# A change to a kernel

A Trainium2 kernel in raw Bass. Each change is traced through the code before it is run; then its result is given, and at the end why.

## The inputs

The reference program's inputs, by name, type and shape:

~~~text
x: float32 [8192, 128]
adj: float32 [8192, 8192]
L0_gnn_gcn_w: float32 [128, 128]
L0_gnn_gcn_b: float32 [128]
L0_gnn_ln_g: float32 [128]
L0_gnn_ln_b: float32 [128]
L0_gnn_w_in: float32 [128, 512]
L0_gnn_conv_w: float32 [256, 4]
L0_gnn_conv_b: float32 [256]
L0_gnn_w_xp: float32 [256, 40]
L0_gnn_w_dt: float32 [8, 256]
L0_gnn_b_dt: float32 [256]
L0_gnn_A_log: float32 [256, 16]
L0_gnn_D_skip: float32 [256]
L0_gnn_w_out: float32 [256, 128]
L0_ffn_W_ih: float32 [512, 128]
L0_ffn_W_hh: float32 [512, 128]
L0_ffn_b_ih: float32 [512]
L0_ffn_b_hh: float32 [512]
L0_ffn_W_lin: float32 [2, 128]
L0_ffn_b_lin: float32 [2]
L0_ffn_fw_att: float32 [1, 128]
L0_ffn_bw_att: float32 [1, 128]
~~~

## The kernel

This version passes the check below. Parts that the changes do not touch are left out, as marked.

~~~python
from contextlib import ExitStack
import numpy as np
import concourse.bass as bass
from concourse import mybir
N = 8192
D = 128
P = 128
CH = 512
NC = N // CH
BLK = N // P
PB = 4
PIECES = BLK // PB
RING = 4
XG = 16
GB = BLK // XG
DIRECT = NC - 3
DI = 256
HV = DI // P
DS = 16
TAPS = 4
HALO = TAPS - 1
DR = 8
BC = 2 * DS
XPW = 3 * BC + DR
SEG = 32
WARM = 32
NSEG = N // SEG
SPC = CH // SEG
HS = NSEG // 2
BG = 2
EPS = 1e-5
TOL = 2.0 ** -21
LN_EXP = "natural_log_exp_and_others"
PARTS = 3
WSIZE = dict(gcn=D, w_in=2 * DI, w_xp=HV * XPW, w_dt=DI, w_out=HV * D, w_ih=4 * D, w_hh=4 * D)
# ... lines 36 to 39 left out
WTOT = _o
VSIZE = dict(gcn_b=1, ln_g=1, ln_b=1, conv_b=HV, conv_w=HV * TAPS, b_dt=HV, d_skip=HV, fw=1, bw=1,
             a_log=HV * DS, w_lin=2, b_lin=2)
VOFF, _o = {}, 0
for _n, _s in VSIZE.items():
    VOFF[_n] = _o
    _o += _s
VTOT = _o
SHARED = [("gcn", 0.5, "pre"), ("cen", 1, "pre"), ("var", 2, "pre"), ("xc0", 4, "pre"), ("xc1", 4.5, "pre"),
          ("z0", 5.5, "pre"), ("z1", 6.5, "pre"), ("dbc", 9, "pre"), ("dt0", 10, "pre"), ("dt1", 10.5, "pre"),
          ("out", 11.5, "post"), ("pcen", 12.5, "post"), ("pvar", 13.5, "post")]
LATE = 4
O_SHARED = 9
POOL_HC = (1, 3, 8, 10)
C_LOAD = {0: 1, 2: 3, 6: 8, 8: 10}
PRE_STEPS = sum(s[2] == "pre" for s in SHARED)
POST_STEPS = sum(s[2] == "post" for s in SHARED)
def shared_index(step, k, pre, post):
    if isinstance(k, int):
        before = PRE_STEPS * (min(k, NC + 1) - 1) + POST_STEPS * max(0, k - 3)
    else:
        before = (PRE_STEPS + POST_STEPS) * k - (PRE_STEPS + 3 * POST_STEPS)
    names = [s[0] for s in SHARED if (pre and s[2] == "pre") or (post and s[2] == "post")]
    return before + names.index(step)
def drains(k):
    return isinstance(k, int) and k >= NC
def pvar_late(k):
    return 3 <= k < NC
def planned(k, s, stage):
    late = dict(pre=8, post=12)[stage]
    if not drains(k) or s < late:
        return s
    return None if s == late else s - 1
def wait(eng, sem, value):
    if not (isinstance(value, int) and value <= 0):
        eng.wait_ge(sem, value)
def hc_count(cs, n, on_pool):
    per = len(POOL_HC) if on_pool else DS - len(POOL_HC)
    if isinstance(cs, int) and cs >= NC - 2:
        assert on_pool
        return per * (NC - 2) + DS * (cs - (NC - 2)) + n + 1
    return per * cs + sum((m in POOL_HC) == on_pool for m in range(n + 1))
def late_row(cs, n):
    return DS * (cs - (NC - 2)) + n
def build(nc, adj_t, x_rows, x_t, weights, vectors, lstm_bias, out_t):
    F32, BF, I32 = mybir.dt.float32, mybir.dt.bfloat16, mybir.dt.int32
    ALU, ACT, AX = mybir.AluOpType, mybir.ActivationFunctionType, mybir.AxisListType
    x1_dram = nc.dram_tensor("x1_scratch", (NC, P, CH), F32, kind="Internal").ap()
    c_dram = nc.dram_tensor("c_scratch", (NC, DS, CH), F32, kind="Internal").ap()
    xl_dram = nc.dram_tensor("xl_scratch", (NC, P, CH), F32, kind="Internal").ap()
    ctx = ExitStack()
    with ctx:
        def sb(name, shape, dt=F32):
            return ctx.enter_context(nc.sbuf_tensor(name, shape, dt))
        def sem(name):
            return ctx.enter_context(nc.semaphore(name))
        xh = sb("xh", [P, (SEG + 1) * NSEG])
        xn = xh[:, 0:N].rearrange("p (b d) -> p b d", d=D)
        hs = xh[:, :].rearrange("p (t s) -> p t s", s=NSEG)
# ... lines 99 to 116 left out
        flag = sb("flag", [1, 1], I32)
        WORK = 29 * 1024 + 128
        work = sb("work", [P, WORK])
        at = [0]
        def carve(n):
            a = at[0]
            at[0] += n
            assert at[0] <= WORK, at[0]
            return work[:, a:a + n]
        def halves(ap):
            return ap.rearrange("p (h t) -> p h t", h=HV)
# ... lines 128 to 151 left out
        def by_token(ap):
            return ap.rearrange("p h (s t) -> p h s t", s=SPC)
        def by_step(ap):
            return ap.rearrange("p h (t s) -> p h s t", s=SPC)
# ... lines 156 to 159 left out
        final = carve(N).rearrange("p (c t) -> p c t", c=NC)
# ... lines 161 to 163 left out
        cum = [carve(NSEG) for _ in range(2)]
# ... lines 165 to 167 left out
        c_in = carve(NSEG)
        tg_c = carve(2 * NSEG)
        tg_c_half = tg_c.rearrange("p (k b s) -> p b k s", k=2, b=2)
        c_st = tg_c[:, NSEG:2 * NSEG]
# ... lines 172 to 176 left out
        alive = carve(1)
        passes = carve(1)
        wlin = carve(P)
        tie = carve(1)
        bw_total = carve(1)
        negfw = carve(1)
        fwbw = carve(1)
        inc = carve(1 + NSEG)
        assert at[0] <= pre_only
        k_seg = c_two[:, 0:NSEG]
        at[0] = pre_only
        o_in = [carve(N // BG).rearrange("p (c t) -> p c t", c=NC // BG) for _ in range(BG)]
        def by_chunk_seg(ap):
            return ap.rearrange("p (c s) -> p c s", s=SPC)
        def W(name, lo=0, hi=None):
            o = WOFF[name]
            return w_sb[:, o + lo:o + (WSIZE[name] if hi is None else hi)]
        def V(name, i=0):
            return v_sb[:, VOFF[name] + i:VOFF[name] + i + 1]
        bank = [ctx.enter_context(nc.psum_tensor(f"bank{i}", [P, CH], F32)) for i in range(8)]
        mixed, shared = bank[0], bank[2]
        da = [bank[1][:, :], bank[7][:, :]]
        y_bank = [bank[0], bank[6]]
        ident = xh[:, CH:CH + P]
        c_late = [xh[:, (2 + i) * CH:(3 + i) * CH] for i in range(LATE)]
        b_bank = [bank[3], bank[4]]
        c_bank = [bank[5], bank[6]]
        cell_gates = [[bank[0], bank[1]], [bank[2], bank[3]]]
        out_gate = [bank[4], bank[5]]
        l_bank = [bank[6], bank[7]]
        count_ps = bank[6][:, NSEG:NSEG + 1]
        o_bank = [bank[2]] * O_SHARED + [bank[i] for i in (7, 1, 3, 7, 6, 7, 6)]
        def sems(names):
            return [sem(n) for n in names.split()]
        consts_in, bias_loaded = sems("consts_in bias_loaded")
        consts_ready, sel_ready, init_done, fold_ready = sems("consts_ready sel_ready init_done fold_ready")
        folded, w_ih_ready, xl_one, xl_last, ones_stored = sems("folded w_ih_ready xl_one xl_last ones_stored")
        o_made, o_saved, o_read, o_placed = sems("o_made o_saved o_read o_placed")
        x_in = [sem(f"x_in{i}") for i in range(XG)]
        adj_in = [sem(f"adj_in{i}") for i in range(RING)]
        xt_in = [sem(f"xt_in{i}") for i in range(2)]
# ... lines 218 to 230 left out
        rem_dt, sum_dt, dt_ready, dtu_ready = sems("rem_dt sum_dt dt_ready dtu_ready")
        b_ready, c_ready, da_ready, dbu_done = sems("b_ready c_ready da_ready dbu_done")
        scan_done, state_saved, hc_done, y_added = sems("scan_done state_saved hc_done y_added")
        y_summed, ident_ready = sems("y_summed ident_ready")
        skip_ready, y_skip, y_ready = sems("skip_ready y_skip y_ready")
        y_half_sum, y_half, last_hc = sems("y_half_sum y_half last_hc")
        x1_stored, psq_ready, prstd_ready = sems("x1_stored psq_ready prstd_ready")
        xl_ready, xl_stored, xls_in = sems("xl_ready xl_stored xls_in")
        lstm_init, guess_ready, gates_ready = sems("lstm_init guess_ready gates_ready")
        out_gate_ready, sg_ready, ig_fc_ready = sems("out_gate_ready sg_ready ig_fc_ready")
        cell_ready, tc_ready, hid_ready = sems("cell_ready tc_ready hid_ready")
        agree_ready, agree_sum, flag_ready = sems("agree_ready agree_sum flag_ready")
        flag_seen, check_step = sems("flag_seen check_step")
        logit_ready, wsel_ready, cum_ready, h2_ready = sems("logit_ready wsel_ready cum_ready h2_ready")
        a_ready, e_ready, fin_ready, inc_ready = sems("a_ready e_ready fin_ready inc_ready")
        total_ready, k_ready, x1_in, out_ready, out_done = sems("total_ready k_ready x1_in out_ready out_done")
        block = ctx.enter_context(nc.Block())
        def iterations(step):
            def flags(k):
                return k < NC, 1 <= k <= NC, 2 <= k <= NC + 1, 3 <= k <= NC + 2
            for k in range(NC + 3):
                step(k, k % 2, *flags(k))
        def wait_hc(eng, cs, n):
            if n < 0:
                cs, n = cs - 1, n + DS
            if isinstance(cs, int) and cs < 0:
                return
            if n in POOL_HC or (isinstance(cs, int) and cs >= NC - 2):
                eng.wait_ge(pool_hc_done, hc_count(cs, n, True))
            else:
                eng.wait_ge(hc_done, hc_count(cs, n, False))
        def make_xl(eng, ops, k):
            eng.wait_ge(prstd_ready, k - 2)
            if isinstance(k, int) and k - 3 >= DIRECT:
                dest = xls[:, k - 3, :]
                eng.wait_ge(adj_used, PIECES * NC)
            else:
                dest = xlc
                wait(eng, xl_stored, 16 * (k - 3))
            ops.tensor_tensor(out=dest, in0=xd, in1=prs, op=ALU.mult).then_inc(xl_ready, 1)
            if isinstance(k, int) and k - 3 >= DIRECT:
                eng.wait_ge(xl_ready, k - 2)
                ops.memset(xls[0:1, k - 3, :], 1.0).then_inc(xl_last if k == NC + 2 else xl_one, 1)
        @block.sync
        def _(sp):
            def load_x(g):
                cols = slice(g * GB * D, (g + 1) * GB * D)
                sp.dma_start(xh[:, cols], x_rows[:, cols]).then_inc(x_in[g], 16)
            load_x(0)
            def load_rows():
                sp.wait_ge(ones_stored, 16)
                sp.wait_ge(xl_stored, 16 * DIRECT)
                sp.dma_start(xls[:, 0:DIRECT, :], xl_dram[0:DIRECT].rearrange("c p t -> p c t")).then_inc(xls_in, 16)
            def step(k, par, adj, pre, scan, post):
                if k == 2:
                    sp.wait_ge(consts_ready, 1)
                    sp.dma_start(xl_dram[0:DIRECT, 0, :].rearrange("c (r d) -> c r d", d=P),
                                 ones_w[0:DIRECT, :].unsqueeze(1).broadcast_to([DIRECT, CH // P, P])).then_inc(ones_stored, 16)
                if post:
                    wait(sp, x1_stored, 16 * (k - 4))
                    sp.dma_start(xt[1 - par], x_t[k - 3]).then_inc(xt_in[1 - par], 16)
                if scan and drains(k):
                    if k == NC:
                        sp.wait_ge(adj_used, PIECES * NC)
                    sp.wait_ge(c_stored, 16 * (k - 1))
                    if k == NC + 1:
                        load_rows()
                    for n in range(DS if k == NC else DS - 1):
                        i = late_row(k - 2, n)
                        if i == LATE:
                            sp.wait_ge(xl_ready, NC - 3)
                            sp.dma_start(xl_dram[NC - 4, 1:P, :], xlc[1:P, :]).then_inc(xl_stored, 16)
                        if i >= LATE:
                            sp.wait_ge(pool_hc_done, len(POOL_HC) * (NC - 2) + i - LATE + 1)
                        sp.dma_start(c_late[i % LATE], c_dram[k - 2, n:n + 1, :].broadcast_to([P, CH])).then_inc(c_late_in[i % LATE], 16)
                if adj:
                    for j in range(PIECES):
                        r = j % RING
                        if j == 6 and not (isinstance(k, int) and k < 4):
                            sp.wait_ge(xl_ready, k - 3)
                            sp.dma_start(xl_dram[k - 4, 1:P, :], xlc[1:P, :]).then_inc(xl_stored, 16)
                        wait(sp, adj_used, PIECES * k + (j - RING + 1))
                        sp.dma_start(ring[:, r * PB * CH:(r + 1) * PB * CH],
                                     adj_t[k, :, j * PB * CH:(j + 1) * PB * CH]).then_inc(adj_in[r], 16)
                        if isinstance(k, int) and k == 0:
                            if j + 1 < XG:
                                load_x(j + 1)
                            if j == PIECES - 1:
                                sp.dma_start(w_sb[:, :], weights).then_inc(consts_in, 16)
                                sp.dma_start(v_sb[:, :], vectors).then_inc(consts_in, 16)
            iterations(step)
            sp.wait_ge(x1_stored, 16 * NC)
            sp.wait_ge(xl_ready, NC)
            sp.dma_start(x1_all, x1_dram.rearrange("c p t -> p c t")).then_inc(x1_in, 16)
            for i in range(NC):
                sp.wait_ge(out_ready, i + 1)
                sp.dma_start(out_t[i], final[:, i, :]).then_inc(out_done, 16)
            sp.wait_ge(out_done, 16 * NC)
        @block.tensor
        def _(pe):
            def fold_bias():
                pe.wait_ge(fold_ready, 6)
                pe.wait_ge(bias_loaded, 16)
                nc.tensor.matmul(shared[:, :], less_first[:, :], W("w_ih"), start=True, stop=False)
                nc.tensor.matmul(shared[:, :], first_row[:, :], bias_rows, start=False, stop=True).then_inc(folded, 1)
                pe.wait_ge(w_ih_ready, 1)
            def step(k, par, adj, pre, scan, post):
# ... lines 338 to 383 left out
                def spread(bank_, ready, row, n, rows=bc_parts[par]):
                    nc.tensor.matmul(bank_[n % 2][:, :], sel[:, row * P:(row + 1) * P],
                                     rows[:, :], start=True, stop=True).then_inc(ready, 1)
                def spread_c(n):
                    if drains(k):
                        pe.wait_ge(hc_done, hc_count(NC - 3, DS - 1, False))
                    elif n in POOL_HC:
                        return
                    elif n >= 2:
                        wait(pe, hc_done, hc_count(cs, n - 2, False))
                    elif not (isinstance(cs, int) and cs == 0):
                        pe.wait_ge(hc_done, hc_count(cs - 1, DS + n - 2, False))
                    spread(c_bank, c_ready, DS + n, 0 if drains(k) else n)
# ... lines 397 to 409 left out
                def mid_slot(s):
                    shared_steps(s, 0.5)
                    if not drains(k):
                        spread_b(s)
# ... lines 414 to 439 left out
                def shared_steps(s, part):
                    for name, slot, stage in SHARED:
                        now = planned(k, s, stage)
                        if now is not None and slot == now + part and (pre if stage == "pre" else post):
                            if name != "pvar" or not pvar_late(k):
                                shared_step(name)
# ... lines 446 to 500 left out
            def inputs(t, b):
                return xls[:, b * (NC // 2):(b + 1) * (NC // 2), bass.ds(t * SPC, SPC)]
            def input_part(t, tau_par, b, alone=False):
                for q in range(3):
                    last = nc.tensor.matmul(cell_gates[b][tau_par][:, q * HS:(q + 1) * HS], W("w_ih", q * D, (q + 1) * D),
                                            inputs(t, b), start=(q == 0), stop=alone and q == 2, skip_group_check=True)
                if alone:
                    last.then_inc(gates_ready, 1)
            def o_alone(t, b):
                nc.tensor.matmul(out_gate[b][:, 0:HS], W("w_ih", 3 * D, 4 * D), inputs(t, b), start=True,
                                 stop=True).then_inc(out_gate_ready, 1)
            def out_part(t, b, placed):
                pe.wait_ge(o_placed, placed)
                nc.tensor.matmul(out_gate[b][:, 0:HS], W("w_hh", 3 * D, 4 * D), hs[:, t, b * HS:(b + 1) * HS],
                                 start=False, stop=True, skip_group_check=True).then_inc(out_gate_ready, 1)
            def o_late(c):
                if c < NC - 1:
                    pe.wait_ge(xl_one, c - DIRECT + 1)
                pe.wait_ge(o_saved, c - 1)
                nc.tensor.matmul(o_bank[c][:, :], W("w_ih", 3 * D, 4 * D), xls[:, c, :], start=True, stop=True).then_inc(o_made, 1)
            def hidden_part(t, tau_par, b, done, first=False):
                if not first:
                    pe.wait_ge(hid_ready, done)
                for q in range(3):
                    last = nc.tensor.matmul(cell_gates[b][tau_par][:, q * HS:(q + 1) * HS], W("w_hh", q * D, (q + 1) * D),
                                            hs[:, t, b * HS:(b + 1) * HS],
                                            start=False, stop=(q == 2), skip_group_check=True)
                last.then_inc(gates_ready, 1)
                out_part(t, b, done)
            def logits(u, q, earlier):
                pe.wait_ge(wsel_ready, earlier + u + 1)
                nc.tensor.matmul(l_bank[q][:, 0:NSEG], wlin, hs[:, u + 1, :], start=True, stop=True).then_inc(logit_ready, 1)
            def two_steps(t, done, first, last_pair, from_zero=False, earlier=None):
                for e in range(2):
                    for b in range(2):
                        if not (from_zero and e == 0):
                            hidden_part(t + e, e, b, done + 2 * (t + e) + (b - 1), first and e == 0)
                        if earlier is not None and b == 1 and not (first and e == 0):
                            logits(t + (e - 1), 1 - e, earlier)
                        if not (last_pair and e == 1):
                            input_part(t + e + 1, 1 - e, b)
            def run_steps(begin, done, from_zero=False, earlier=None):
                two_steps(begin, done, True, False, from_zero, earlier)
                with pe.Fori(begin + 2, SEG - 3, 2) as t:
                    two_steps(t, done, False, False, False, earlier)
                two_steps(SEG - 2, done, False, True, False, earlier)
# ... lines 547 to 552 left out
                else:
                    pe.wait_ge(xl_one, NC - DIRECT - 1)
                    pe.wait_ge(xl_last, 1)
                    input_part(SEG - WARM, 0, b, True)
                    o_alone(SEG - WARM, b)
                    o_late(NC - 1)
            run_steps(SEG - WARM, -2 * (SEG - WARM), from_zero=True)
            for b in range(2):
                input_part(0, 0, b)
            pe.wait_ge(guess_ready, 1)
            with pe.While(lambda: pe.snap(go_on)):
                pn = pe.snap(pass_no)
                run_steps(0, 2 * SEG * pn + 2 * WARM, earlier=SEG * pn)
                pe.wait_ge(hid_ready, 2 * SEG * pn + 2 * (WARM + SEG))
                logits(SEG - 1, 1, SEG * pn)
                pe.wait_ge(agree_ready, pn + 1)
                nc.tensor.matmul(count_ps, ones_w[:, :], agree, start=True, stop=True).then_inc(agree_sum, 1)
                for b in range(2):
                    input_part(0, 0, b)
                pe.wait_ge(flag_ready, pn + 1)
                pe.sem_inc(flag_seen, 1)
                pe.reg_load(go_on, flag[0:1, 0:1])
# ... lines 575 to 597 left out
                def written(name):
                    act.wait_ge(shared_written, shared_index(name, k, pre, post) + 1)
# ... lines 600 to 616 left out
                    def tap(i, dest):
                        for h in range(HV):
                            if i == 0:
                                last = nc.scalar.activation(dest[:, h, :], xc[q][:, h, i:i + CH], ACT.Identity,
                                                            bias=V("conv_b", h), scale=V("conv_w", h * TAPS + i))
                            else:
                                last = nc.scalar.activation(dest[:, h, :], xc[q][:, h, i:i + CH], ACT.Copy,
                                                            scale=V("conv_w", h * TAPS + i))
                        last.then_inc(tap_ready, 1)
# ... lines 626 to 690 left out
                def post_deviation(k, pre, post, parts=(0, 1)):
                    i = shared_index("pvar", k, pre, post)
                    if 0 in parts:
                        act.wait_ge(shared_written, i + 1)
                        nc.scalar.activation(prs, shared[:, :], ACT.Ln, bias=eps[:, :]).then_inc(shared_read, 1)
                    if 1 in parts:
                        act.wait_ge(shared_read, i + 1)
                        nc.scalar.activation(prs, prs, ACT.Exp, scale=-0.5).then_inc(prstd_ready, 1)
                def save_o(c):
                    act.wait_ge(o_made, c + 1)
                    if c == 0:
                        act.wait_ge(dtu_ready, NC)
                        act.wait_ge(c_stored, 16 * NC)
                    nc.scalar.activation(o_in[c // (NC // BG)][:, c % (NC // BG), :], o_bank[c][:, :], ACT.Copy).then_inc(o_saved, 1)
                def load_c(n):
                    i = POOL_HC.index(n)
                    b = (len(POOL_HC) * par + i) % 2
                    act.wait_ge(c_stored, 16 * (cs + 1))
                    wait(act, pool_hc_done, hc_count(cs, n, True) - 2)
                    act.dma_start(c_rows[b], c_dram[cs, n:n + 1, :].broadcast_to([P, CH])).then_inc(c_row_in[b], 16)
                def save_state(c, n):
                    act.wait_ge(scan_done, HV * DS * c + HV * (n + 1))
                    nc.scalar.activation(hstate[:, HV * n:HV * n + HV], hb[n % 2][:, :, CH - 1],
                                         ACT.Copy).then_inc(state_saved, 1)
# ... lines 715 to 756 left out
            def save_o_late(c):
                act.wait_ge(o_made, c + 1)
                nc.scalar.activation(o_in[1][:, c - NC // BG, :], o_bank[c][:, :], ACT.Copy).then_inc(o_saved, 1)
            def place_o(t, b):
                nc.scalar.activation(out_gate[b][:, 0:HS], o_in[b][:, :, bass.ds(t * SPC, SPC)], ACT.Copy).then_inc(o_placed, 1)
            def cell_step(t, e, done, following, opening=False):
                for b in range(2):
                    act.wait_ge(gates_ready, done + b + 1)
                    g = cell_gates[b][e]
                    nc.scalar.activation(tg_c_half[:, b, 0, :], g[:, 2 * HS:3 * HS], ACT.Tanh)
                    nc.scalar.activation(g[:, 0:2 * HS], g[:, 0:2 * HS], ACT.Sigmoid).then_inc(sg_ready, 1)
                    act.wait_ge(out_gate_ready, done + b + 1)
                    nc.scalar.activation(sg[b], out_gate[b][:, 0:HS], ACT.Sigmoid).then_inc(o_read, 1)
                    if opening:
                        if b == 1:
                            save_o_late(NC - 2)
                            save_o_late(NC - 1)
                        act.wait_ge(o_saved, NC // BG if b == 0 else NC)
                    act.wait_ge(o_read, done + b + 1)
                    place_o(following, b)
                    act.wait_ge(cell_ready, done + b + 1)
                    nc.scalar.activation(tc[b], c_st[:, b * HS:(b + 1) * HS], ACT.Tanh).then_inc(tc_ready, 1)
            def double(u, q, earlier):
                act.wait_ge(a_ready, earlier + u + 1)
                nc.scalar.activation(h2[q], hs[:, u + 1, :], ACT.Copy, scale=2.0).then_inc(h2_ready, 1)
# ... lines 782 to 810 left out
        def _(pool):
# ... lines 812 to 833 left out
            def step(k, par, adj, pre, scan, post):
                cs, q = k - 2, 1 - par
                def add_tap(s):
                    i = s - 4
                    pool.wait_ge(tap_ready, TAPS * (k - 1) + (i + 1))
                    if i > 1:
                        pool.wait_ge(tap_done, HALO * (k - 1) + (i - 1))
                    nc.gpsimd.tensor_tensor(out=wd, in0=wd, in1=(wa, wb, wc)[i - 1], op=ALU.add).then_inc(tap_done, 1)
# ... lines 842 to 866 left out
                def make_dtu():
                    pool.wait_ge(dt_ready, k)
                    nc.gpsimd.tensor_tensor(out=dtu[q], in0=dt[q], in1=u[q], op=ALU.mult).then_inc(dtu_ready, 1)
                def post_part(s):
                    if s == 0 and not drains(k):
                        pool.wait_ge(y_added, (DS - 1) * (k - 2))
                        pool.wait_ge(skip_ready, k - 2)
                        nc.gpsimd.tensor_tensor(out=yv, in0=yv, in1=acc, op=ALU.add).then_inc(y_skip, 1)
                        if pvar_late(k - 1):
                            make_xl(pool, nc.gpsimd, k - 1)
                        gate_y()
                def gate_y():
                    pool.wait_ge(y_skip, k - 2)
                    pool.wait_ge(sz_ready, k - 2)
                    nc.gpsimd.tensor_tensor(out=by_step(yp), in0=by_token(yv), in1=by_token(sz[q]), op=ALU.mult).then_inc(y_ready, 1)
                def add(n):
                    wait_hc(pool, cs, n)
                    if n == 1:
                        wait_hc(pool, cs, 0)
                    if n > 1:
                        pool.wait_ge(y_added, (DS - 1) * cs + (n - 1))
                    nc.gpsimd.tensor_tensor(out=acc, in0=hc[0] if n == 1 else acc, in1=hc[n % 2],
                                            op=ALU.add).then_inc(y_added, 1)
# ... lines 890 to 910 left out
                if drains(k) and k == NC:
                    pool.wait_ge(adj_used, PIECES * NC)
                    nc.gpsimd.memset(ident, 0.0).then_inc(ident_ready, 1)
                    pool.wait_ge(ident_ready, 1)
                    nc.gpsimd.affine_select(out=ident, in_=ident, compare_op=ALU.not_equal, fill=1.0, base=0,
# ... lines 916 to 948 left out
            pool.reg_mov(go_on, 1)
            pool.sem_inc(a_ready, 2)
            pool.wait_ge(x1_in, 16)
            with pool.While(lambda: pool.snap(go_on)):
                pn = pool.snap(pass_no)
                with pool.Fori(0, SEG - 1, 2) as t:
                    for e in range(2):
                        cols = bass.ds((t + e) * SPC, SPC)
                        pool.wait_ge(h2_ready, SEG * pn + (t + e + 1))
                        nc.gpsimd.tensor_tensor(out=final[:, :, cols], in0=by_chunk_seg(h2[e]), in1=x1_all[:, :, cols],
                                                op=ALU.add).then_inc(a_ready, 1)
                pool.wait_ge(flag_ready, pn + 1)
                pool.sem_inc(flag_seen, 1)
                pool.reg_load(go_on, flag[0:1, 0:1])
                pool.reg_add(pass_no, pass_no, 1)
        @block.vector
        def _(dve):
            nc.vector.memset(mean_w[:, :], 1.0 / D)
            nc.vector.memset(eps[:, :], EPS)
            nc.vector.memset(less_one[:, :], -1.0)
            nc.vector.memset(hstate[:, :], 0.0)
            nc.vector.memset(xc[0][:, :, 0:HALO], 0.0).then_inc(halo_ready, 1)
            nc.vector.memset(ones_w[:, :], 1.0).then_inc(consts_ready, 1)
            def blocks(g):
                return slice(GB * g, GB * g + GB)
            def spread(k, g):
                return stat[:, k, blocks(g)].unsqueeze(2).broadcast_to([P, GB, D])
            def centre(g):
                dve.wait_ge(x_in[g], 16)
                nc.vector.reduce_sum(stat[:, 0, blocks(g)], xn[:, blocks(g), :], axis=AX.X).then_inc(row_sum, 1)
                dve.wait_ge(row_sum, g + 1)
                nc.vector.tensor_scalar(stat[:, 0, blocks(g)], stat[:, 0, blocks(g)], 1.0 / D, None, ALU.mult).then_inc(row_mean, 1)
                dve.wait_ge(row_mean, g + 1)
                nc.vector.tensor_tensor(out=xn[:, blocks(g), :], in0=xn[:, blocks(g), :], in1=spread(0, g),
                                        op=ALU.subtract).then_inc(row_centred, 1)
            centre(0)
            for g in range(XG):
# ... lines 986 to 990 left out
                nc.vector.tensor_tensor(out=xn[:, blocks(g), :], in0=xn[:, blocks(g), :], in1=spread(3, g),
                                        op=ALU.mult).then_inc(xn_ready, 1)
                if g == 0:
                    centre(1)
            dve.wait_ge(init_done, 1)
            nc.vector.tensor_scalar(a_neg[:, :], a_neg[:, :], -1.0, None, ALU.mult).then_inc(init_done, 1)
            n = [0]
            def link(ins):
                n[0] += 1
                ins.then_inc(check_step, 1)
                dve.wait_ge(check_step, n[0])
            def step(k, par, adj, pre, scan, post):
                cs, q = k - 2, 1 - par
                def written(name):
                    dve.wait_ge(shared_written, shared_index(name, k, pre, post) + 1)
# ... lines 1006 to 1035 left out
                def both(ap):
                    return ap[:, :].unsqueeze(1).broadcast_to([P, HV, CH])
                def make_dbu(n):
                    dve.wait_ge(b_ready, DS * cs + n + 1)
                    wait(dve, scan_done, HV * (DS * cs + n - 1) if isinstance(cs, int) else HV * DS * cs + HV * (n - 1))
                    nc.vector.tensor_tensor(out=dbu[n % 2], in0=dtu[par], in1=both(b_bank[n % 2]),
                                            op=ALU.mult).then_inc(dbu_done, 1)
                def make_hc(n):
                    dve.wait_ge(c_ready, hc_count(cs, n, False))
                    dve.wait_ge(scan_done, HV * DS * cs + HV * (n + 1))
                    wait(dve, y_added, (DS - 1) * cs + (max(n - 2, 1) if n >= 2 else n - 1))
                    nc.vector.tensor_tensor(out=hc[n % 2], in0=hb[n % 2], in1=both(c_bank[n % 2]),
                                            op=ALU.mult).then_inc(hc_done, 1)
                def make_last_hc():
                    n = DS - 1
                    dve.wait_ge(c_ready, hc_count(NC - 3, n, False) + 1)
                    dve.wait_ge(scan_done, HV * DS * cs + HV * (n + 1))
                    dve.wait_ge(y_summed, DS * (cs - (NC - 2)) + (n - 1))
                    nc.vector.tensor_tensor(out=hc[n % 2], in0=hb[n % 2], in1=both(c_bank[0]), op=ALU.mult).then_inc(last_hc, 1)
                def after_scan(n):
                    if not drains(k) and n not in POOL_HC:
                        make_hc(n)
                    if k == NC + 1 and n == DS - 1:
                        make_last_hc()
# ... lines 1060 to 1075 left out
                for s in range(16):
# ... lines 1077 to 1086 left out
                    for h in range(HV):
# ... lines 1088 to 1092 left out
                        nc.vector.tensor_tensor_scan(hb[s % 2][:, h, :], da[h], dbu[s % 2][:, h, :],
                                                     hstate[:, HV * s + h:HV * s + h + 1],
                                                     ALU.mult, ALU.add).then_inc(scan_done, 1)
                    if s >= 1:
                        after_scan(s - 1)
# ... lines 1098 to 1106 left out
            checks = 6
            def cell_step(t, e, done, between=None):
                for b in range(2):
                    seg = slice(b * HS, (b + 1) * HS)
                    dve.wait_ge(sg_ready, done + b + 1)
                    nc.vector.tensor_tensor(out=ig_fc[b].rearrange("p (k s) -> p k s", k=2),
                                            in0=cell_gates[b][e][:, 0:2 * HS].rearrange("p (k s) -> p k s", k=2),
                                            in1=tg_c_half[:, b], op=ALU.mult).then_inc(ig_fc_ready, 1)
                    dve.wait_ge(ig_fc_ready, done + b + 1)
                    nc.vector.tensor_tensor(out=c_st[:, seg], in0=ig_fc[b][:, 0:HS], in1=ig_fc[b][:, HS:2 * HS],
                                            op=ALU.add).then_inc(cell_ready, 1)
                    if between is not None:
                        between[2 * b]()
                    dve.wait_ge(tc_ready, done + b + 1)
                    nc.vector.tensor_tensor(out=hs[:, t + 1, seg], in0=sg[b], in1=tc[b],
                                            op=ALU.mult).then_inc(hid_ready, 1)
                    if between is not None:
                        between[2 * b + 1]()
            with dve.Fori(SEG - WARM, SEG - 1, 2) as t:
                for e in range(2):
                    cell_step(t + e, e, 2 * (t + e) - 2 * (SEG - WARM))
            dve.wait_ge(hid_ready, 2 * WARM)
            nc.vector.tensor_copy(hs[:, 0, 1:NSEG], hs[:, SEG, 0:NSEG - 1])
            link(nc.vector.tensor_copy(c_in[:, 1:NSEG], c_st[:, 0:NSEG - 1]))
            nc.vector.tensor_copy(c_st, c_in).then_inc(guess_ready, 1)
            dve.sem_inc(wsel_ready, 2)
            dve.wait_ge(x1_stored, 16 * NC)
            dve.wait_ge(guess_ready, 1)
            links_before = n[0]
            with dve.While(lambda: dve.snap(go_on)):
                pn = dve.snap(pass_no)
                hid_base = 2 * SEG * pn + 2 * WARM
                done = SEG * pn
                def select(u, q):
                    dve.wait_ge(logit_ready, done + u + 1)
                    nc.vector.scalar_tensor_tensor(out=wsel[q], in0=l_bank[q][:, 0:NSEG], scalar=tie, in1=hs[:, u + 1, :],
                                                   op0=ALU.is_gt, op1=ALU.mult).then_inc(wsel_ready, 1)
                def accumulate(u, q):
                    dve.wait_ge(wsel_ready, done + u + 3)
                    nc.vector.tensor_tensor(out=cum[q], in0=cum[1 - q], in1=wsel[q], op=ALU.add).then_inc(cum_ready, 1)
                def own_term(u, q):
                    cols = bass.ds(u * SPC, SPC)
                    dve.wait_ge(a_ready, done + u + 3)
                    nc.vector.scalar_tensor_tensor(out=final[:, :, cols], in0=by_chunk_seg(wsel[q]), scalar=negfw,
                                                   in1=final[:, :, cols], op0=ALU.mult, op1=ALU.add).then_inc(e_ready, 1)
                def sum_term(u, q):
                    cols = bass.ds(u * SPC, SPC)
                    dve.wait_ge(e_ready, done + u + 1)
                    dve.wait_ge(cum_ready, SEG * pn + pn + u + 2)
                    nc.vector.scalar_tensor_tensor(out=final[:, :, cols], in0=by_chunk_seg(cum[q]), scalar=fwbw,
                                                   in1=final[:, :, cols], op0=ALU.mult, op1=ALU.add).then_inc(fin_ready, 1)
                def side(u, q):
                    return [lambda: select(u, q), lambda: accumulate(u, q), lambda: own_term(u, q), lambda: sum_term(u, q)]
                base = checks * pn + links_before
                k = [0]
                def then(ins):
                    k[0] += 1
                    ins.then_inc(check_step, 1)
                    dve.wait_ge(check_step, base + k[0])
                nc.vector.memset(cum[1], 0.0).then_inc(cum_ready, 1)
                cell_step(0, 0, hid_base)
                cell_step(1, 1, hid_base + 2)
                then(nc.vector.tensor_tensor(out=c_tol, in0=c_in[:, 1:NSEG], in1=c_in[:, 1:NSEG], op=ALU.mult))
                nc.vector.tensor_scalar(c_tol, c_tol, 1.0, TOL * TOL, ALU.max, ALU.mult)
                with dve.Fori(2, SEG - 1, 2) as t:
                    for e in range(2):
                        cell_step(t + e, e, hid_base + 2 * (t + e), side(t + (e - 2), e))
                dve.wait_ge(hid_ready, hid_base + 2 * SEG)
                E = NSEG - 1
                nc.vector.tensor_tensor(out=diff[:, E:2 * E], in0=c_st[:, 0:E], in1=c_in[:, 1:NSEG], op=ALU.subtract)
                then(nc.vector.tensor_tensor(out=diff[:, 0:E], in0=hs[:, SEG, 0:E], in1=hs[:, 0, 1:NSEG], op=ALU.subtract))
                then(nc.vector.tensor_tensor(out=diff, in0=diff, in1=diff, op=ALU.mult))
                nc.vector.tensor_tensor(out=diff[:, E:2 * E], in0=diff[:, E:2 * E], in1=c_tol, op=ALU.is_le)
                then(nc.vector.tensor_scalar(diff[:, 0:E], diff[:, 0:E], TOL * TOL, None, ALU.is_le))
                nc.vector.reduce_sum(agree, diff, axis=AX.X).then_inc(agree_ready, 1)
                nc.vector.tensor_copy(hs[:, 0, 1:NSEG], hs[:, SEG, 0:E])
                then(nc.vector.tensor_scalar(passes, passes, 1.0, None, ALU.add))
                nc.vector.tensor_scalar(alive, passes, float(NSEG), None, ALU.is_lt)
                then(nc.vector.tensor_copy(c_in[:, 1:NSEG], c_st[:, 0:E]))
                nc.vector.tensor_copy(c_st, c_in)
                dve.wait_ge(agree_sum, pn + 1)
                nc.vector.scalar_tensor_tensor(out=flag[:, :], in0=count_ps[0:1, :], scalar=float(2 * E * P),
                                               in1=alive[0:1, :], op0=ALU.is_lt, op1=ALU.mult).then_inc(flag_ready, 1)
                for last in (SEG - 2, SEG - 1):
                    for part in side(last, last % 2):
                        part()
                nc.vector.tensor_tensor_scan(inc[:, 1:1 + NSEG], cum[1], cum[1], inc[:, 0:1], ALU.add,
                                             ALU.bypass).then_inc(inc_ready, 1)
                dve.wait_ge(inc_ready, pn + 1)
                nc.vector.tensor_tensor(out=bw_total, in0=inc[:, NSEG:1 + NSEG], in1=V("bw"), op=ALU.mult).then_inc(total_ready, 1)
                dve.wait_ge(total_ready, pn + 1)
                nc.vector.tensor_scalar(k_seg, inc[:, 0:NSEG], fwbw, bw_total, ALU.mult, ALU.add).then_inc(k_ready, 1)
                dve.wait_ge(k_ready, pn + 1)
                dve.wait_ge(fin_ready, SEG * pn + SEG)
                dve.wait_ge(flag_ready, pn + 1)
                dve.sem_inc(flag_seen, 1)
                dve.reg_load(go_on, flag[0:1, 0:1])
                assert k[0] == checks
                dve.reg_add(pass_no, pass_no, 1)
            for i in range(NC):
                o = final[:, i, :].rearrange("p (t s) -> p t s", s=SPC)
                add = k_seg[:, i * SPC:(i + 1) * SPC].unsqueeze(1).broadcast_to([P, SEG, SPC])
                nc.vector.tensor_tensor(out=o, in0=o, in1=add, op=ALU.add).then_inc(out_ready, 1)
_INS = ["adj_t", "x_rows", "x_t", "weights", "vectors", "lstm_bias"]
def kernel(**inputs):
    import concourse.bacc as bacc
    from concourse.bass_utils import run_bass_kernel_spmd
    a = {k: np.asarray(v) for k, v in inputs.items()}
    g, f = "L0_gnn_", "L0_ffn_"
    x, adj = a["x"], a["adj"]
    def by_half(v):
        v = v.reshape(HV, P, -1)
        return np.concatenate([v[h] for h in range(HV)], axis=1)
    w_xp = a[g + "w_xp"]
    w_xp = np.concatenate([w_xp[:, DR:]] * PARTS + [w_xp[:, :DR]], axis=1)
    w_dt = np.zeros((P, DI), np.float32)
    w_dt[PARTS * BC:XPW] = a[g + "w_dt"]
    weights = np.concatenate([a[g + "gcn_w"], a[g + "w_in"], by_half(w_xp), w_dt, by_half(a[g + "w_out"]),
                              a[f + "W_ih"].T, a[f + "W_hh"].T], axis=1)
    def col(v):
        return v.reshape(P, 1)
    vectors = np.concatenate([col(a[g + "gcn_b"]), col(a[g + "ln_g"]), col(a[g + "ln_b"]), by_half(a[g + "conv_b"]),
                              by_half(a[g + "conv_w"]), by_half(a[g + "b_dt"]), by_half(a[g + "D_skip"]),
                              col(a[f + "fw_att"]), col(a[f + "bw_att"]), by_half(a[g + "A_log"]),
                              a[f + "W_lin"].T, np.broadcast_to(a[f + "b_lin"], (P, 2))], axis=1)
    arrays = dict(
        adj_t=adj.reshape(NC, CH, P, BLK).transpose(0, 2, 3, 1).reshape(NC, P, BLK * CH),
        x_rows=x.reshape(P, BLK * D),
        x_t=x.reshape(NC, SPC, SEG, D).transpose(0, 3, 2, 1).reshape(NC, D, CH),
        weights=weights, vectors=vectors,
        lstm_bias=np.stack([a[f + "b_ih"], a[f + "b_hh"]]),
    )
    arrays = {k: np.ascontiguousarray(v) for k, v in arrays.items()}
    nc = bacc.Bacc("TRN2", target_bir_lowering=False, num_devices=1)
    args = [nc.dram_tensor(n, arrays[n].shape, mybir.dt.from_np(arrays[n].dtype), kind="ExternalInput").ap() for n in _INS]
    out = nc.dram_tensor("out_t", (NC, P, CH), mybir.dt.float32, kind="ExternalOutput").ap()
    build(nc, *args, out)
    r = run_bass_kernel_spmd(nc, [arrays], core_ids=[0])
    out_t = r.results[0]["out_t"].reshape(NC, D, SEG, SPC).transpose(0, 3, 2, 1)
    return np.ascontiguousarray(out_t.reshape(N, D))
~~~

## The check

Each version is built for the chip and then run in the instruction-level simulator with its race detector on. The run must end, and the outputs must be finite and agree with the reference within bounds. A version can fail by a data race, a semaphore race, a deadlock, NaN or inf, wrong values, a read of memory that it has not written, or a refusal by the build. The simulator fills memory that was never written with NaN and refuses most reads of bytes that still belong to an earlier tile.

## Change 1, to the kernel above

~~~diff
--- before.py
+++ after.py
@@ -49,6 +49,9 @@
           ("z0", 5.5, "pre"), ("z1", 6.5, "pre"), ("dbc", 9, "pre"), ("dt0", 10, "pre"), ("dt1", 10.5, "pre"),
           ("out", 11.5, "post"), ("pcen", 12.5, "post"), ("pvar", 13.5, "post")]
 LATE = 4
+POOL_OUT = (11, 12, 13, 14, 15)
+DVE_OUT = tuple(i for i in range(NC) if i not in POOL_OUT)
+OUT_ORDER = (0, 1, 11, 2, 3, 12, 4, 5, 13, 6, 7, 14, 8, 9, 15, 10)
 O_SHARED = 9
 POOL_HC = (1, 3, 8, 10)
 C_LOAD = {0: 1, 2: 3, 6: 8, 8: 10}
@@ -186,6 +189,9 @@
         k_seg = c_two[:, 0:NSEG]
         at[0] = pre_only
         o_in = [carve(N // BG).rearrange("p (c t) -> p c t", c=NC // BG) for _ in range(BG)]
+        def last_sum(i, k):
+            return (final[:, i, :].rearrange("p (t s) -> p t s", s=SPC),
+                    k[:, i * SPC:(i + 1) * SPC].unsqueeze(1).broadcast_to([P, SEG, SPC]))
         def by_chunk_seg(ap):
             return ap.rearrange("p (c s) -> p c s", s=SPC)
         def W(name, lo=0, hi=None):
@@ -205,6 +211,7 @@
         out_gate = [bank[4], bank[5]]
         l_bank = [bank[6], bank[7]]
         count_ps = bank[6][:, NSEG:NSEG + 1]
+        k_bank = bank[7][:, NSEG:2 * NSEG]
         o_bank = [bank[2]] * O_SHARED + [bank[i] for i in (7, 1, 3, 7, 6, 7, 6)]
         def sems(names):
             return [sem(n) for n in names.split()]
@@ -237,13 +244,13 @@
         x1_stored, psq_ready, prstd_ready = sems("x1_stored psq_ready prstd_ready")
         xl_ready, xl_stored, xls_in = sems("xl_ready xl_stored xls_in")
         lstm_init, guess_ready, gates_ready = sems("lstm_init guess_ready gates_ready")
-        out_gate_ready, sg_ready, ig_fc_ready = sems("out_gate_ready sg_ready ig_fc_ready")
+        out_gate_ready, sg_ready, ig_fc_ready, k_placed = sems("out_gate_ready sg_ready ig_fc_ready k_placed")
         cell_ready, tc_ready, hid_ready = sems("cell_ready tc_ready hid_ready")
         agree_ready, agree_sum, flag_ready = sems("agree_ready agree_sum flag_ready")
         flag_seen, check_step = sems("flag_seen check_step")
         logit_ready, wsel_ready, cum_ready, h2_ready = sems("logit_ready wsel_ready cum_ready h2_ready")
         a_ready, e_ready, fin_ready, inc_ready = sems("a_ready e_ready fin_ready inc_ready")
-        total_ready, k_ready, x1_in, out_ready, out_done = sems("total_ready k_ready x1_in out_ready out_done")
+        total_ready, k_ready, x1_in, out_ready, out_pool, out_done = sems("total_ready k_ready x1_in out_ready out_pool out_done")
         block = ctx.enter_context(nc.Block())
         def iterations(step):
             def flags(k):
@@ -322,10 +329,26 @@
             sp.wait_ge(x1_stored, 16 * NC)
             sp.wait_ge(xl_ready, NC)
             sp.dma_start(x1_all, x1_dram.rearrange("c p t -> p c t")).then_inc(x1_in, 16)
-            for i in range(NC):
-                sp.wait_ge(out_ready, i + 1)
-                sp.dma_start(out_t[i], final[:, i, :]).then_inc(out_done, 16)
-            sp.wait_ge(out_done, 16 * NC)
+            sp.sem_inc(out_done, 16)
+            pass_no = sp.alloc_register("sp_pass")
+            go_on = sp.alloc_register("sp_go")
+            sp.reg_mov(pass_no, 0)
+            sp.reg_mov(go_on, 1)
+            with sp.While(lambda: sp.snap(go_on)):
+                pn = sp.snap(pass_no)
+                for i in OUT_ORDER:
+                    if i == OUT_ORDER[-1]:
+                        sp.wait_ge(flag_ready, pn + 1)
+                        sp.sem_inc(flag_seen, 1)
+                        sp.reg_load(go_on, flag[0:1, 0:1])
+                    if i in POOL_OUT:
+                        sp.wait_ge(out_pool, len(POOL_OUT) * pn + (POOL_OUT.index(i) + 1))
+                    else:
+                        sp.wait_ge(out_ready, len(DVE_OUT) * pn + (DVE_OUT.index(i) + 1))
+                    sp.dma_start(out_t[i], final[:, i, :]).then_inc(out_done, 16)
+                sp.wait_ge(out_done, 16 * NC * pn + (16 * NC + 16))
+                sp.sem_inc(flag_seen, 1)
+                sp.reg_add(pass_no, pass_no, 1)
         @block.tensor
         def _(pe):
             def fold_bias():
@@ -559,9 +582,9 @@
             run_steps(SEG - WARM, -2 * (SEG - WARM), from_zero=True)
             for b in range(2):
                 input_part(0, 0, b)
-            pe.wait_ge(guess_ready, 1)
             with pe.While(lambda: pe.snap(go_on)):
                 pn = pe.snap(pass_no)
+                pe.wait_ge(guess_ready, pn + 1)
                 run_steps(0, 2 * SEG * pn + 2 * WARM, earlier=SEG * pn)
                 pe.wait_ge(hid_ready, 2 * SEG * pn + 2 * (WARM + SEG))
                 logits(SEG - 1, 1, SEG * pn)
@@ -955,8 +978,14 @@
                     for e in range(2):
                         cols = bass.ds((t + e) * SPC, SPC)
                         pool.wait_ge(h2_ready, SEG * pn + (t + e + 1))
+                        pool.wait_ge(out_done, 16 * NC * pn + 16)
                         nc.gpsimd.tensor_tensor(out=final[:, :, cols], in0=by_chunk_seg(h2[e]), in1=x1_all[:, :, cols],
                                                 op=ALU.add).then_inc(a_ready, 1)
+                pool.wait_ge(k_ready, pn + 1)
+                pool.wait_ge(fin_ready, SEG * pn + SEG)
+                for i in POOL_OUT:
+                    o, add = last_sum(i, k_seg)
+                    nc.gpsimd.tensor_tensor(out=o, in0=o, in1=add, op=ALU.add).then_inc(out_pool, 1)
                 pool.wait_ge(flag_ready, pn + 1)
                 pool.sem_inc(flag_seen, 1)
                 pool.reg_load(go_on, flag[0:1, 0:1])
@@ -1125,13 +1154,8 @@
             with dve.Fori(SEG - WARM, SEG - 1, 2) as t:
                 for e in range(2):
                     cell_step(t + e, e, 2 * (t + e) - 2 * (SEG - WARM))
-            dve.wait_ge(hid_ready, 2 * WARM)
-            nc.vector.tensor_copy(hs[:, 0, 1:NSEG], hs[:, SEG, 0:NSEG - 1])
-            link(nc.vector.tensor_copy(c_in[:, 1:NSEG], c_st[:, 0:NSEG - 1]))
-            nc.vector.tensor_copy(c_st, c_in).then_inc(guess_ready, 1)
             dve.sem_inc(wsel_ready, 2)
             dve.wait_ge(x1_stored, 16 * NC)
-            dve.wait_ge(guess_ready, 1)
             links_before = n[0]
             with dve.While(lambda: dve.snap(go_on)):
                 pn = dve.snap(pass_no)
@@ -1163,6 +1187,14 @@
                     k[0] += 1
                     ins.then_inc(check_step, 1)
                     dve.wait_ge(check_step, base + k[0])
+                E = NSEG - 1
+                dve.wait_ge(hid_ready, hid_base)
+                nc.vector.tensor_copy(hs[:, 0, 1:NSEG], hs[:, SEG, 0:E])
+                then(nc.vector.tensor_copy(c_in[:, 1:NSEG], c_st[:, 0:E]))
+                nc.vector.tensor_copy(c_st, c_in).then_inc(guess_ready, 1)
+                dve.wait_ge(guess_ready, pn + 1)
+                then(nc.vector.tensor_scalar(passes, passes, 1.0, None, ALU.add))
+                nc.vector.tensor_scalar(alive, passes, float(NSEG), None, ALU.is_lt)
                 nc.vector.memset(cum[1], 0.0).then_inc(cum_ready, 1)
                 cell_step(0, 0, hid_base)
                 cell_step(1, 1, hid_base + 2)
@@ -1172,41 +1204,41 @@
                     for e in range(2):
                         cell_step(t + e, e, hid_base + 2 * (t + e), side(t + (e - 2), e))
                 dve.wait_ge(hid_ready, hid_base + 2 * SEG)
-                E = NSEG - 1
+                select(SEG - 2, 0)
                 nc.vector.tensor_tensor(out=diff[:, E:2 * E], in0=c_st[:, 0:E], in1=c_in[:, 1:NSEG], op=ALU.subtract)
                 then(nc.vector.tensor_tensor(out=diff[:, 0:E], in0=hs[:, SEG, 0:E], in1=hs[:, 0, 1:NSEG], op=ALU.subtract))
+                select(SEG - 1, 1)
                 then(nc.vector.tensor_tensor(out=diff, in0=diff, in1=diff, op=ALU.mult))
                 nc.vector.tensor_tensor(out=diff[:, E:2 * E], in0=diff[:, E:2 * E], in1=c_tol, op=ALU.is_le)
                 then(nc.vector.tensor_scalar(diff[:, 0:E], diff[:, 0:E], TOL * TOL, None, ALU.is_le))
                 nc.vector.reduce_sum(agree, diff, axis=AX.X).then_inc(agree_ready, 1)
-                nc.vector.tensor_copy(hs[:, 0, 1:NSEG], hs[:, SEG, 0:E])
-                then(nc.vector.tensor_scalar(passes, passes, 1.0, None, ALU.add))
-                nc.vector.tensor_scalar(alive, passes, float(NSEG), None, ALU.is_lt)
-                then(nc.vector.tensor_copy(c_in[:, 1:NSEG], c_st[:, 0:E]))
-                nc.vector.tensor_copy(c_st, c_in)
+                for last in (SEG - 2, SEG - 1):
+                    accumulate(last, last % 2)
+                    dve.wait_ge(cum_ready, SEG * pn + pn + (last + 2))
+                nc.vector.tensor_tensor_scan(inc[:, 1:1 + NSEG], cum[1], cum[1], inc[:, 0:1], ALU.add,
+                                             ALU.bypass).then_inc(inc_ready, 1)
+                own_term(SEG - 2, 0)
+                own_term(SEG - 1, 1)
+                dve.wait_ge(inc_ready, pn + 1)
+                nc.vector.tensor_tensor(out=bw_total, in0=inc[:, NSEG:1 + NSEG], in1=V("bw"), op=ALU.mult).then_inc(total_ready, 1)
+                sum_term(SEG - 2, 0)
+                sum_term(SEG - 1, 1)
                 dve.wait_ge(agree_sum, pn + 1)
                 nc.vector.scalar_tensor_tensor(out=flag[:, :], in0=count_ps[0:1, :], scalar=float(2 * E * P),
                                                in1=alive[0:1, :], op0=ALU.is_lt, op1=ALU.mult).then_inc(flag_ready, 1)
-                for last in (SEG - 2, SEG - 1):
-                    for part in side(last, last % 2):
-                        part()
-                nc.vector.tensor_tensor_scan(inc[:, 1:1 + NSEG], cum[1], cum[1], inc[:, 0:1], ALU.add,
-                                             ALU.bypass).then_inc(inc_ready, 1)
-                dve.wait_ge(inc_ready, pn + 1)
-                nc.vector.tensor_tensor(out=bw_total, in0=inc[:, NSEG:1 + NSEG], in1=V("bw"), op=ALU.mult).then_inc(total_ready, 1)
                 dve.wait_ge(total_ready, pn + 1)
                 nc.vector.tensor_scalar(k_seg, inc[:, 0:NSEG], fwbw, bw_total, ALU.mult, ALU.add).then_inc(k_ready, 1)
-                dve.wait_ge(k_ready, pn + 1)
+                nc.vector.tensor_scalar(k_bank, inc[:, 0:NSEG], fwbw, bw_total, ALU.mult, ALU.add).then_inc(k_placed, 1)
+                dve.wait_ge(k_placed, pn + 1)
                 dve.wait_ge(fin_ready, SEG * pn + SEG)
+                for i in DVE_OUT:
+                    o, add = last_sum(i, k_bank)
+                    nc.vector.tensor_tensor(out=o, in0=o, in1=add, op=ALU.add).then_inc(out_ready, 1)
                 dve.wait_ge(flag_ready, pn + 1)
                 dve.sem_inc(flag_seen, 1)
                 dve.reg_load(go_on, flag[0:1, 0:1])
                 assert k[0] == checks
                 dve.reg_add(pass_no, pass_no, 1)
-            for i in range(NC):
-                o = final[:, i, :].rearrange("p (t s) -> p t s", s=SPC)
-                add = k_seg[:, i * SPC:(i + 1) * SPC].unsqueeze(1).broadcast_to([P, SEG, SPC])
-                nc.vector.tensor_tensor(out=o, in0=o, in1=add, op=ALU.add).then_inc(out_ready, 1)
 _INS = ["adj_t", "x_rows", "x_t", "weights", "vectors", "lstm_bias"]
 def kernel(**inputs):
     import concourse.bacc as bacc
~~~

### Trace

1. Hunks in order.
- POOL_OUT, DVE_OUT and OUT_ORDER split the 16 output chunks 5 to 11.
- `last_sum` views `final` chunk i and 16 columns of a k vector.
- `k_bank` is bank 7, columns 256 to 511.
- Semaphores `k_placed` and `out_pool` are new.
- SP's output loop becomes a While over passes, with `out_done` raised by 16 at the start.
- PE's `guess_ready` wait moves into the loop with value pn+1.
- Pool waits on `out_done` before writing `final`, and sums its five chunks each pass.
- DVE's seed copies of hs, c_in and c_st and the pass counter move to the start of each pass.
- DVE's tail is reordered, k is also written to PSUM, and the final sums move into the loop.

2. Output lists. DVE_OUT is 0..10, 11 entries. OUT_ORDER names 0..10 ascending, with 11..15 ascending between them, 16 distinct values. The SP thresholds are `11*pn + index + 1` and `5*pn + index + 1`. In pass 0 chunk 10 needs `out_ready` 11, and in pass 1 chunk 0 needs 12. DVE issues 11 increments a pass and Pool 5, so the values match.

3. Seeding. In pass 0 `dve.wait_ge(hid_ready, hid_base)` asks for 64, which is 2*WARM. In pass 1 it asks for 128, reached by the 64 hidden writes of pass 0. The hs copy is followed by the linked c_in copy, then c_st, then a wait on `guess_ready`. Does PE read hs[:,0] too early? `pe.wait_ge(guess_ready, pn + 1)` precedes `run_steps`, whose first `hidden_part` skips the hid_ready wait. PE's old reads of hs[:,0] fed `gates_ready`, then ACT's `sg_ready`, then the hidden writes that DVE waited for, so the overwrite is ordered too.

4. Removed waits ahead of DVE's While: `hid_ready 2*WARM`, `guess_ready 1` and the link. The first two reappear in the loop. The link becomes a `then`. The thens in the new pass are c_in, passes, c_tol, diff subtract, diff square and is_le: six, equal to `checks = 6`. `links_before` is read from n[0], so one link fewer shifts the base consistently. `passes` still rises once before `alive` is tested in each pass; `alive` is read by the flag long after, past later waits on the same engine.

5. Tail selects. Could `select(SEG - 2, 0)` wait for ever? It needs `logit_ready` done+31. PE emits logits(30, 0) in the last pair at e=1, b=1, needing `wsel_ready` 32pn+31, which is 2 initial plus selects 0..28. Logits(31) needs 32pn+32, select 29. Both selects ran in the Fori. `select(SEG - 1, 1)` then finds done+32, and only afterwards does PE wait on `agree_ready`. There is no cycle.

6. PSUM at that point. select(30) reads bank 6 while PE may write bank 7, a different bank. The count matmul in bank 6 follows `agree_ready`, which comes after both selects on DVE. `count_ps` is read after `agree_sum`.

7. Accumulation counts. `cum_ready` gains 33 a pass: the memset and 32 accumulates. After accumulate(30) the count is 33pn+32, equal to the loop's `SEG*pn + pn + 32`; after 31 it is 33pn+33. accumulate(31) writes cum[1] and leaves cum[0], which the later sum_term(30, 0) still reads. The scan comes after the second wait. own_term(30) waits `a_ready` 32pn+33, Pool's add for u=30; own_term(31) waits one more. sum_term waits on `e_ready` and `cum_ready` with counts that hold in this order.

8. `k_bank`. 256 fp32 columns from column 256 end exactly at the 2 KiB bank end. It does not overlap l_bank[1], columns 0..255. The DVE write is fp32, legal by the Trainium skill's PSUM page, and each sum has one PSUM input, k_bank, beside SBUF `final`. Pool uses k_seg in SBUF, as that engine cannot touch PSUM.

9. Can PE enter bank 7 while DVE reads k_bank? The next bank-7 matmul is logits(1, 1) of the next pass. It follows hidden work that needs `guess_ready` pn+2 and hidden writes issued after DVE's eleven sums on its FIFO queue. Early `input_part(0, 0, b)` touches banks 0 and 2 only. A later first_mm clears bits, not data, and k_bank is rewritten before its next read.

10. Pool sums. Pool waits `k_ready` pn+1 and all 32 `fin_ready`, so every sum_term has landed. Pool and DVE then update different chunks of `final`. Does DVE overwrite k_seg while Pool still reads it? The next k_seg write follows own_term waits on the next pass's `a_ready`, which Pool issues after its sums. That orders k_seg itself. Whether c_two shares bytes with LSTM buffers lies in left-out lines. The same holds for diff against wsel, whose tail selects now precede diff.

11. Reuse of `final`. Pool waits `out_done` 256pn+16. In pass 0 SP's initial 16 meets it; SP's first DMA needs sums that depend on Pool, so the initial increment is ordered before any DMA. In pass 1 the value is 272, reachable only when all 16 DMAs have landed. No pass-1 DMA can supply increments early. SP also waits 272 before the next pass, which orders the repeated writes to out_t.

12. DMA semaphore warning. The Trainium skill's DMA page says to dedicate a semaphore that is 0 at first DMA use. `sp.sem_inc(out_done, 16)` makes it 16. Is arithmetic harmed? All waits include the extra 16 and remain totals, so no partial completion passes. A refusal by the builder cannot be derived from the printed lines; this stays a small doubt.

13. The flag. SP reads it after `flag_ready` and before issuing chunk 10's DMA. Pool's next additions wait for that DMA, DVE's own_terms wait for those additions, and the next flag write comes later. Extra `flag_seen` increments could disturb an equality count only in an unseen waiter; no printed line waits on it.

14. Whole cycle. DVE's sums need none of SP's stores of the same pass. SP needs DVE and Pool, and Pool's next pass needs SP. ACT's doubling may stall on Pool, but pass pn's DVE sums do not need the next pass's ACT. The chain advances. After the final flag of 0, each engine finishes its current pass, and SP waits for all outputs. Earlier passes' outputs are replaced by the last.

15. No printed line gives a certain fault. The riskiest new access is Pool overwriting `final` while SP still stores it, and `pool.wait_ge(out_done, 16 * NC * pn + 16)` closes it. Remaining doubts are hidden aliases of c_two and diff, and the pre-raised DMA semaphore. The forecast is a pass.

Verdict before the run: it passes the check (chance of passing: 77 in 100).

### Result

The version passed the check.

## Why change 1 passed

A near version failed with a data race:

~~~text
RaceCondition: Single-core race (core 0)
READ(work) without proper synchronization with prior op WRITE(work) which is DVE instruction #1595, but this READ is only synchronized with DVE instructions through #1593.
Prior Instruction I-13113 : DVE TensorTensor wait:S[wsel_ready]>=R[DVE_tmp_13110] out=[dt.float32@work_set+16896:[[29824, 128], [1, 256]]] in=[dt.float32@work_set+17152:[[29824, 128], [1, 256]], dt.float32@work_set+16384:[[29824, 128], [1, 256]]] op=AluOpType.add  update:S[cum_ready]++1
[cut]
~~~

From that version to this one:

~~~diff
--- before.py
+++ after.py
@@ -1215,4 +1215,5 @@
                 for last in (SEG - 2, SEG - 1):
                     accumulate(last, last % 2)
+                    dve.wait_ge(cum_ready, SEG * pn + pn + (last + 2))
                 nc.vector.tensor_tensor_scan(inc[:, 1:1 + NSEG], cum[1], cum[1], inc[:, 0:1], ALU.add,
                                              ALU.bypass).then_inc(inc_ready, 1)
~~~

The place most easily broken is the pair of running sums in the new tail. `accumulate(SEG - 2, 0)` writes `cum[0]`, and `accumulate(SEG - 1, 1)` reads it at once as `cum[1 - q]`. Both wait only on `wsel_ready`, and both selects now come earlier, so that semaphore says nothing about the first sum.

The added `dve.wait_ge(cum_ready, SEG * pn + pn + (last + 2))` closes it. The memset and accumulates 0 to 30 give 33pn+32, exactly the first trip's value; the second trip's 33pn+33 likewise orders the scan's read of `cum[1]`.

Without that line the near version raced. The prior instruction I-13113 adds 17152 and 16384 into 16896. Offsets 16896 and 17152 lie 256 elements apart, as the two `cum` buffers are carved, so this is likely `accumulate(30)` writing `cum[0]`. The reader is cut off; the likely one is `accumulate(31)`.

In the earlier kernel, `side` ended with `sum_term`, whose `cum_ready` wait stood before the next accumulate. The reordering removed that cover.

The rule comes from the message, and the Trainium skill's VectorE page agrees: the DRAIN does not make a same-engine read after write safe without a semaphore. The near version on a chip: not run.

The trace in hindsight. The forecast was right. Step 7 comes nearest: it recounts the wait as 33pn+32 and 33pn+33 correctly and ties the second to the scan. It never states that `accumulate(31)` reads `cum[0]`, so the first wait's purpose is missed, and step 15 names `out_done` as the riskiest point instead. One aside is wrong: step 10 says that the tail selects now precede `diff`, but only `select(SEG - 2, 0)` does; `select(SEG - 1, 1)` stands after the two subtractions that write `diff`. 

Step 10's doubts about `c_two` and `diff` rested on left-out lines, as did step 13's unseen waiter on `flag_seen`. The pass shows that neither these nor step 12's raised `out_done` fails the check; it settles nothing for the chip.

To carry over. When a reordering splits a helper sequence such as select, accumulate, own_term, sum_term on VectorE, list which wait inside the old sequence covered each buffer passed from one call to the next, and check that a completion wait still stands between that write and its read.
